# A change to a kernel

A Trainium2 kernel in raw Bass. Each change is traced through the code before it is run; then its result is given, and at the end why.

## The inputs

From the reference program:

~~~python
kernel_name = 'mk_decoder_postln_d1_seqx_r4_4ed880'
~~~

The reference program's inputs, by name, type and shape:

~~~text
x: float32 [4, 512, 512]
ctx_2048: float32 [4, 512, 512]
L0_attn_Wqkv: float32 [512, 1536]
L0_attn_bqkv: float32 [1536]
L0_attn_Wo: float32 [512, 512]
L0_attn_bo: float32 [512]
L0_xattn_w: float32 [512]
L0_xattn_u: float32 [512]
L0_ffn_gate_w: int32 [2048, 512]
L0_ffn_gate_scale: float32 [2048]
L0_ffn_up_w: int32 [2048, 512]
L0_ffn_up_scale: float32 [2048]
L0_ffn_down_w: int32 [512, 2048]
L0_ffn_down_scale: float32 [512]
~~~

## The kernel

This version passes the check below. Parts that the changes do not touch are left out, as marked.

~~~python
from contextlib import ExitStack
import concourse.bass as bass
from concourse import mybir
ALU = mybir.AluOpType
ACT = mybir.ActivationFunctionType
F32 = mybir.dt.float32
F16 = mybir.dt.float16
BF16 = mybir.dt.bfloat16
B, S, D, NH, HD, I = 4, 512, 512, 16, 32, 2048
P = 128
T = S // P
NG = B * T
NHG = 4 * NG
IT = I // P
WS = 64.0
SC = 1.0 / (float(HD) ** 0.5 * WS * WS)
EPS = 1e-5
EOFF = {0: 0, 1: 128, 2: 384, 3: 768}
FBANK = (0, 1, 2, 3, 4)
TRI = ((2,), (1, 3), (0,))
TOFF = {0: 0, 1: 512, 3: 896, 2: 1024}
TBASE = {0: 1024, 1: 512, 2: 0}
CHUNKS = ((0, 128), (512, 640), (1024, 1536), (128, 512), (640, 1024))
# ... lines 24 to 36 stand in the diff
    def __init__(self):
        self.order, self.slot, self.held_back, self.place = [], 0, [], {}
        self.bank, self.before, self.unfinished = {}, {}, set()
        self.owner = {k: None for k in range(8)}
        self.turns = {k: 0 for k in range(8)}
        self.n_units = 0
    def add(self, *piece):
        self.place[piece] = len(self.order)
        self.order.append(piece)
    def late(self, slots, task):
        self.held_back.append((self.slot + slots, task))
        self.held_back.sort(key=lambda x: x[0])
    def tick(self):
        self.slot += 1
        while self.held_back and self.held_back[0][0] <= self.slot:
            self.held_back.pop(0)[1]()
    def flush(self, until=None):
        while self.held_back and until not in self.place:
            self.held_back.pop(0)[1]()
    def unit(self, *piece, pool=GBANK):
        def emptied(k):
            last = self.owner[k]
            never = (2 if last in self.unfinished else 1) << 30
            return (self.place.get(EMPTIED[last[0]](*last[1:]), never) if last else -1, self.turns[k])
        k = min(pool, key=emptied)
        if self.owner[k]:
            self.flush(EMPTIED[self.owner[k][0]](*self.owner[k][1:]))
        self.n_units += 1
# ... lines 65 to 70 stand in the diff
    "later": lambda b: ("suf", b),
    "pv": lambda n: ("t2", n),
    "sv": lambda n: ("t1", n),
    "spread": lambda n, which: ("t3", n) if which else ("eb", n),
    "wo": lambda b, t: ("r1", b, t),
# ... lines 76 to 86 stand in the diff
    add, late, tick = tt.add, tt.late, tt.tick
    def qk_units(n):
        def part(kind, p):
            if p == 0:
                tt.unit("qk", n, kind)
                tt.unfinished.add(("qk", n, kind))
            add("qk", n, kind, p)
            if p == 2:
                tt.unfinished.discard(("qk", n, kind))
                late(1, lambda: add("high", n, kind))
                late(2, lambda: low(kind))
        def low(kind):
            add("low", n, kind)
            add("put", n, kind)
            if kind == "k":
                late(0, lambda: add("stack", n))
        return [lambda kind=kind, p=p: part(kind, p) for kind in "qk" for p in range(3)]
    def v_units(b):
        def part(t, p):
# ... lines 106 to 109 left out
            if p == 2:
                tt.unfinished.discard(("v", b, t))
                late(1, lambda: add("vtake", b, t))
                if t == T - 1:
                    late(4, later)
        def later():
            tt.unit("later", b)
            add("later", b)
            late(1, lambda: add("suf", b))
        return [lambda t=t, p=p: part(t, p) for t in range(T) for p in range(3)]
    def wo_units(b):
        def part(t, p):
            if p == 0:
                tt.flush(("ol", 4 * b + 3))
                tt.unit("wo", b, t)
                tt.unfinished.add(("wo", b, t))
            add("wo", b, t, p)
            if p == 2:
                tt.unfinished.discard(("wo", b, t))
                late(1, lambda: residual(t))
        def residual(t):
            add("r1", b, t)
            if t == T - 1:
                add("rstd", 0, b, 0, T)
                late(1, lambda: add("norm", 0, b, 0, T))
        return [lambda t=t, p=p: part(t, p) for t in range(T) for p in range(3)]
# ... lines 136 to 139 left out
        add("score", H, i)
    def weigh(H, i):
        add("weigh", H, i)
        late(2, lambda: add("exp", H, i))
    def turn(H, item):
# ... lines 145 to 151 stand in the diff
        if which == 0:
            late(1, lambda: add("eb", n))
    def normed(n, hold):
        def first():
            add("t1", n)
            add("t2", n)
        tt.unfinished.discard(("pv", n))
        late(2, first)
        return lambda: (late(1, lambda: add("t3", n)), late(1 + hold, lambda: add("oh", n)),
                        late(4 + hold, lambda: add("ol", n)))
    def wkv(b, c):
        def ek():
            if b or c:
                tt.flush(("divide", *divmod(T * b + c - 1, T), T - 1))
            add("ek", b, c)
        tt.flush(("norm", 0, b, 0, T))
        tt.unit("x1t", b, c)
        add("x1t", b, c)
        late(1, ek)
        late(2, lambda: add("scan_q", b, c))
        late(3, lambda: add("scan_p", b, c))
        for k in range(T):
            late(4 + k, lambda k=k: add("divide", b, c, k))
    def yt(b, t):
        def residual():
            add("r2", b, t)
            if t == T - 1:
                add("rstd", 1, b, 0, T)
                late(1, lambda: add("norm", 1, b, 0, T))
                if b + 1 < B:
                    add("load_ct", b + 1)
        tt.flush(("divide", b, T - 1, T - 1))
        tt.unit("yt", b, t)
        add("yt", b, t)
        late(3, residual)
    def x2t(b, c):
        tt.flush(("norm", 1, b, 0, T))
        tt.unit("x2t", b, c)
        add("x2t", b, c)
        add("x2h", b, c)
        add("x2l", b, c)
    def gu_parts(b, it, pools):
        def part(p):
            name = "gate" if p < 2 else "up"
            if p % 2 == 0:
                tt.unit(name, b, it, pool=pools[p // 2])
                tt.unfinished.add((name, b, it))
            add(name, b, it, p % 2)
            if p % 2:
# ... lines 201 to 207 stand in the diff
                add("hl", b, it)
        return [lambda p=p: part(p) for p in range(4)]
    def gu(b, it):
        for u in gu_parts(b, it, (FBANK, FBANK)):
            u()
    def y(b, t):
# ... lines 214 to 218 left out
        late(1, lambda: last(b, t))
# ... lines 220 to 232 left out
    tick()
    tick()
    add("split_w", 3)
    add("split_w", 4)
    for u in v_units(0):
        u()
        tick()
    for i in (3, 2, 1, 0):
        score(0, i)
        weigh(0, i)
        tick()
    extra = {}
    def at(n, slot, *piece):
        extra.setdefault((n, slot), []).append(piece)
    at(1, 1, "load_second")
    at(1, 6, "small")
    at(2, WOS, "split_wo")
    for k in range(T):
        at(3, 3, "load_f", "wu", k)
    for b in range(B):
        at(b + 1, 3, "load_rest", b)
# ... lines 254 to 273 stand in the diff
    rest = {}
    def finish(n, slot):
        g = (n + 1) % T
        s0 = NSLOT[g]
        if slot == s0:
# ... lines 279 to 282 left out
        if slot == s0 + SP2:
            spread(n, 1)
            rest[n]()
    for n in range(NG):
        b, g = divmod(n, T)
        qs = qk_units(n + 2) if n + 2 < NG else []
        if n == 0:
            todo = [(qk_units(1), 0, 6), (qs, 9, 16)]
        elif g == T - 1:
            vs = v_units(b + 1) if b + 1 < B else []
# ... lines 293 to 301 stand in the diff
            todo = [(wos[WCUT2:], W2, W3), (qs, QOFF, 16)]
        else:
            todo = [(qs, QOFF, 16)]
        per = [[] for _ in range(16)]
        for units, s0, s1 in todo:
            for k, u in enumerate(units):
                per[s0 + k * (s1 - s0) // len(units)].append(u)
        for slot in range(16):
            h, k = divmod(slot, 4)
            H = 4 * n + h
            tick()
            if H + 1 < NHG:
                score(H + 1, 3 - k)
            if n and slot == PVS:
                tt.unit("pv", n - 1)
                tt.unfinished.add(("pv", n - 1))
                add("pv", n - 1)
            if slot_turn[k] and H >= slot_turn[k][0]:
                turn(H - slot_turn[k][0], slot_turn[k][1])
            if H + 1 < NHG:
                weigh(H + 1, 3 - k)
            if n:
                finish(n - 1, slot)
            for u in per[slot]:
                u()
            for what, *a in extra.get((n, slot), ()):
# ... lines 328 to 334 left out
        late(1, lambda n=n: add("expand", n))
    for k in range(T):
        add("load_f", "wd", k)
    turn(NHG - 1, 2)
    tt.unit("pv", NG - 1)
    add("pv", NG - 1)
    spread(NG - 1, 0)
    tt.unit("sv", NG - 1)
    add("sv", NG - 1)
    rest[NG - 1] = normed(NG - 1, 0)
    tick()
    spread(NG - 1, 1)
# ... lines 347 to 384 stand in the diff
    def __init__(self, e):
        self.e, self.had = e, {}
    def wait_ge(self, sem, value):
        if self.had.get(id(sem), 0) < value:
            self.had[id(sem)] = value
            self.e.wait_ge(sem, value)
def decoder_layer(nc, xT, x, ctxT, wqkv, bqk, bv, wo, bo, wcol, ucol, gateT, gsc, upT, usc, downT, dsc,
                  cmask, ccnt, clt, out):
    with ExitStack() as ctx:
        build(nc, ctx, xT, x, ctxT, wqkv, bqk, bv, wo, bo, wcol, ucol, gateT, gsc, upT, usc, downT, dsc,
              cmask, ccnt, clt, out)
def build(nc, ctx, xT, x, ctxT, wqkv, bqk, bv, wo, bo, wcol, ucol, gateT, gsc, upT, usc, downT, dsc,
          cmask, ccnt, clt, out):
    def sb(stack, name, shape, dt):
        return stack.enter_context(nc.sbuf_tensor(name, shape, dt))
    wu = sb(ctx, "wu", [P, T, I], F16)
# ... lines 401 to 407 stand in the diff
    SUF = sb(ctx, "suf", [P, B, 16], F32)
    CNT, CLIP = sb(ctx, "cnt", [P, 16], F32), sb(ctx, "clip", [P, T], F32)
    BO = sb(ctx, "bo", [P, D], F32)
    DS = BO
    BQK, BV = sb(ctx, "bqk", [P, 8], F32), sb(ctx, "bv", [P, T], F32)
    WC, UC = sb(ctx, "wc", [P, T], F32), sb(ctx, "uc", [P, T], F32)
    EW, NMU, MU2 = sb(ctx, "ew", [P, T], F32), sb(ctx, "nmu", [P, T], F32), sb(ctx, "mu2", [P, T], F32)
    GS, US, GT, CC = (sb(ctx, n, [P, IT], F32) for n in ("gs", "us", "gt", "cc"))
    NT, HALF = sb(ctx, "nt", [P, 1], F32), sb(ctx, "half", [P, T], F32)
    NM, DEN, EM, D2 = (sb(ctx, n, [P, 4, 16], F32) for n in ("nm", "den", "em", "d2"))
    ST, MV = sb(ctx, "st", [P, 12, T, 6], F32), sb(ctx, "mv", [P, 12, T, 2], F32)
    VE, RS = sb(ctx, "ve", [P, 12, T], F32), sb(ctx, "rs", [P, 12, T], F32)
    with ExitStack() as a:
        wqh, wql = sb(a, "wqh", [P, T, 3 * D], F16), sb(a, "wql", [P, T, 3 * D], F16)
        QS, KS = sb(a, "qs", [P, 2, 4, S], F16), sb(a, "ks", [P, 2, 4, S], F16)
        XT = sb(a, "xt", [P, 2, S], F32)
        xh, xl = sb(a, "xh", [P, T, S], F16), sb(a, "xl", [P, T, S], F16)
        HILO = {"q": sb(a, "qhl", [P, 2, S], F16), "k": sb(a, "khl", [P, 2, S], F16)}
        VV = sb(a, "v", [P, 2, T, D], F32)
        EE = sb(a, "ee", [P, 7 * 1280], F32)
        RX, EX, EB = (sb(a, n, [P, S], F32) for n in ("rx", "ex", "eb"))
        oh, ol = sb(a, "oh", [P, T, S], F16), sb(a, "ol", [P, T, S], F16)
    with ExitStack() as f:
        wg = sb(f, "wg", [P, T, I], F16)
        RINGS = [(sb(f, f"th{k}", [P, S], F32), sb(f, f"hf{k}", [P, S], F32)) for k in (0, 1)]
        wd = sb(f, "wd", [P, IT, D], F16)
        x2h, x2l = sb(f, "x2h", [P, 2, T, S], F16), sb(f, "x2l", [P, 2, T, S], F16)
        HS = [(sb(f, f"hh{it}", [P, S], BF16), sb(f, f"hl{it}", [P, S], F16)) for it in range(IT)]
        sb(f, "pad1", [P, 15 * 256], F32)
        RINGS.append((sb(f, "th2", [P, S], F32), sb(f, "hf2", [P, S], F32)))
        YS = sb(f, "ys", [P, 2, D], F32)
    E = [EE[:, k * 1280:(k + 1) * 1280] for k in range(3)]
    ET = [EE[:, (k + 3) * 1280:(k + 4) * 1280] for k in range(4)]
    STG = EE[:, 0:T * 3 * D].rearrange("p (k n) -> p k n", k=T)
    PSB = ctx.enter_context(nc.psum_tensor("psb", [P, 8, 512], F32))
    SCR = nc.dram_tensor("parts", (NG, 2, 2, P, S), F16).ap()
# ... lines 444 to 446 left out
    WF = {"wu": (wu, upT), "wg": (wg, gateT), "wd": (wd, downT)}
    const_of = {"ident": (IDENT[:], cmask[:, S:S + P]), "mask": (MASK[:], cmask[:, 0:S]), "cnt": (CNT[:], ccnt[:, 0:16]),
                "clip": (CLIP[:], ccnt[:, 16:20]), "lt": (LT[:], clt), "bv": (BV[:], bv), "bo": (BO[:], bo),
                "wc": (WC[:], wcol), "uc": (UC[:], ucol), "gs": (GS[:], gsc), "us": (US[:], usc)}
    tt = timetable()
    bank, before = tt.bank, tt.before
    sems = {}
    def sem(name):
        if name not in sems:
            sems[name] = ctx.enter_context(nc.semaphore("s_" + name))
        return sems[name]
    count, done = {}, {}
    for name, *a in tt.order:
        if name in ("qk", "v", "wo", "gate", "up") and a[-1] != (1 if name in ("gate", "up") else 2):
            continue
        key = (name, a[0]) if name == "zero" else (name, "qk".index(a[1])) if name == "put" else name
        count[key] = count.get(key, 0) + 1
        a = a[:-1] if name in ("qk", "v", "wo", "gate", "up") else a
        done[(name, *a)] = count[key]
    def by(name, *a):
        return sem(name), done[(name, *a)]
# ... lines 468 to 475 left out
    def by_stack(n, kind):
        return sem(f"stack{kind}{n % 2}"), 64 * (n // 2 + 1)
    def by_norm(kind, b, t):
        return sem(f"norm{kind}"), 4 * b + t + 1
    def by_zero(name, k):
        return sem("zero_" + name), k + 1
# ... lines 482 to 488 left out
    def ring(b, it):
        z = b * IT + it
        return RINGS[z % 2 if z < EARLY else (z - EARLY) % 3]
    def ring_had(b, it):
        z = b * IT + it
        return max([k + 1 for k in range(z) if ring(0, k) is ring(b, it)], default=0)
    def parts_of(w):
        return [(c, a0, a1) for c, (a0, a1) in enumerate(CHUNKS) if a0 <= w < a1][0]
    def staged(b, k):
        return CT[:, k, :] if b == 0 and k >= 2 else XT[:, k % 2, :]
    block = ctx.enter_context(nc.Block())
    @block.tensor
    def _(e):
# ... lines 502 to 505 left out
        def qk(n, kind, p):
            b, g = divmod(n, T)
            c0 = (0 if kind == "q" else D) + g * P
            bk = bank["qk", n, kind]
# ... lines 510 to 515 left out
            for k in range(T):
                mm = e.matmul(PSB[:, bk, :], wt[:, k, c0:c0 + P], xt[:, k, :], start=(p == 0 and k == 0),
# ... lines 518 to 520 left out
        def v(b, t, p):
            bk = bank["v", b, t]
# ... lines 523 to 528 left out
            for k in range(T):
                mm = e.matmul(PSB[:, bk, :], xt[:, k, t * P:(t + 1) * P], wt[:, k, 2 * D:3 * D],
# ... lines 531 to 533 left out
        def later(b):
            bk = bank["later", b]
# ... lines 536 to 538 left out
            for g in range(T):
                for j in range(1, T):
                    mm = e.matmul(PSB[:, bk, 4 * g:4 * g + 4], VV[:, b % 2, j, g * P:(g + 1) * P],
                                  LT[:, P + 4 * j:P + 4 * j + 4], start=(j == 1), stop=(j == T - 1))
            mm.then_inc(sem("later"), 1)
        def score(H, i):
            n, h = divmod(H, 4)
            sl, w = n % 2, P * (i + 1)
            emptied(("score", H, i))
            pe.wait_ge(*by_stack(n, "q"))
            pe.wait_ge(*by_stack(n, "k"))
            e.matmul(PSB[:, bank["score", H, i], 0:w], QS[:, sl, h, i * P:(i + 1) * P], KS[:, sl, h, 0:w],
                     start=True, stop=True).then_inc(sem("score"), 1)
        def turn(H, item):
            bk, base = bank["turn", H, item], TBASE[item]
            blocks = [(j, i) for j in TRI[item] for i in range(j, T)]
            emptied(("turn", H, item))
            pe.wait_ge(*by("exp", H, min(i for _, i in blocks)))
            pe.wait_ge(*by_consts())
            for j, i in blocks:
                o = TOFF[j] - base + (i - j) * P
                mm = e.transpose(PSB[:, bk, o:o + P], E[H % 3][:, EOFF[i] + j * P:EOFF[i] + (j + 1) * P], IDENT[:])
            mm.then_inc(sem("turn"), 1)
        def pv(n):
            b, g = divmod(n, T)
# ... lines 564 to 569 stand in the diff
                    mm = e.matmul(PSB[32 * h:32 * h + 32, bk, j * P:S],
                                  VV[:, b % 2, j, g * P + 32 * h:g * P + 32 * h + 32],
                                  ET[h][:, TOFF[j]:TOFF[j] + (T - j) * P], start=(j == 0), stop=(j == T - 1))
            mm.then_inc(sem("pv"), 1)
        def sv(n):
            b, g = divmod(n, T)
# ... lines 576 to 578 left out
            for j in range(T):
                mm = e.matmul(PSB[:, bank["sv", n], j * P:(j + 1) * P], VV[:, b % 2, j, g * P:(g + 1) * P], LT[:, 0:P],
                              start=True, stop=True)
            mm.then_inc(sem("sv"), 1)
        def spread(n, which):
            emptied(("spread", n, which))
            pe.wait_ge(sem("rx" if which else "ex"), n + 1)
            src = RX if which else EX
            for i in range(T):
                mm = e.transpose(PSB[:, bank["spread", n, which], i * P:(i + 1) * P], src[:, i * P:(i + 1) * P], IDENT[:])
            mm.then_inc(sem(f"spread{which}"), 1)
        def wo_part(b, t, p):
            bk = bank["wo", b, t]
# ... lines 592 to 597 left out
            for k in range(T):
                mm = e.matmul(PSB[:, bk, :], ot[:, k, t * P:(t + 1) * P], wt[:, k, :], start=(p == 0 and k == 0),
# ... lines 600 to 602 left out
        def flip(name, b, k, src):
            for c in range(T):
                mm = e.transpose(PSB[:, bank[name, b, k], c * P:(c + 1) * P], src(c), IDENT[:])
            mm.then_inc(sem(name), 1)
        def gate_up(name, b, it, half):
            bk, wt, s = bank[name, b, it], wg if name == "gate" else wu, b % 2
            if half == 0:
# ... lines 610 to 612 left out
                pe.wait_ge(*by_zero("wg", T - 1))
                pe.wait_ge(*by_zero("wu", T - 1))
            for k in (2 * half, 2 * half + 1):
                for xt in (x2h, x2l):
                    mm = e.matmul(PSB[:, bk, :], wt[:, k, it * P:(it + 1) * P], xt[:, s, k, :],
                                  start=(k == 0 and xt is x2h), stop=(k == T - 1 and xt is x2l))
            if half:
                mm.then_inc(sem(name), 1)
# ... lines 621 to 628 stand in the diff
                mm = e.matmul(PSB[:, bk, :], HS[it][1][:, t * P:(t + 1) * P], wd[:, it, :], start=False,
                              stop=(it == IT - 1))
            mm.then_inc(sem("y"), 1)
        for name, *a in tt.order:
            if name == "qk":
# ... lines 634 to 640 left out
            elif name == "turn":
                turn(*a)
            elif name == "pv":
                pv(*a)
# ... lines 645 to 655 left out
            elif name == "yt":
                b, t = a
                emptied(("yt", b, t))
                pe.wait_ge(sem("y2"), 4 * b + 4)
                flip("yt", b, t, lambda c: CT[:, c, t * P:(t + 1) * P])
            elif name == "x2t":
                b, c = a
                emptied(("x2t", b, c))
                pe.wait_ge(*by_norm(1, b, T - 1))
                flip("x2t", b, c, lambda t: X[b][:, t, c * P:(c + 1) * P])
            elif name in ("gate", "up"):
# ... lines 667 to 670 left out
    def _(e):
# ... lines 672 to 678 left out
        def split_w(c):
            a0, a1 = CHUNKS[c]
            act.wait_ge(sem(f"w{c}"), 16)
            e.activation(wqh[:, :, a0:a1], STG[:, :, a0:a1], ACT.Copy, scale=WS).then_inc(sem("wh"), 1)
        def high(n, kind):
            col = BQK[:, T * "qk".index(kind) + n % T:T * "qk".index(kind) + n % T + 1]
# ... lines 685 to 688 left out
            e.activation(HILO[kind][:, 0, :], PSB[:, bank["qk", n, kind], :], ACT.Identity,
                         bias=col).then_inc(sem("high"), 1)
        def vtake(b, t):
            act.wait_ge(*by("v", b, t))
            if b >= 2:
                act.wait_ge(*by("pv", 4 * b - 5))
                act.wait_ge(*by("sv", 4 * b - 5))
            e.activation(VV[:, b % 2, t, :], PSB[:, bank["v", b, t], :], ACT.Copy,
                         scale=1.0 / WS).then_inc(sem("vtake"), 1)
        def exp(H, i):
            n, h = divmod(H, 4)
            col, dst = 4 * h + i, E[H % 3][:, EOFF[i]:EOFF[i] + P * (i + 1)]
            act.wait_ge(*by("weigh", H, i))
            e.activation(dst, dst, ACT.Exp, bias=NM[:, n % 4, col:col + 1], scale=-1.0,
                         accum_out=DEN[:, n % 4, col:col + 1]).then_inc(sem("exp"), 1)
        def et(H, item):
            n, h = divmod(H, 4)
            base, width = TBASE[item], P * sum(T - j for j in TRI[item])
            act.wait_ge(*by("turn", H, item))
            if n:
                act.wait_ge(*by("pv", n - 1))
            else:
                act.wait_ge(*by_split_w(len(CHUNKS) - 1))
            e.activation(ET[h][:, base:base + width], PSB[:, bank["turn", H, item], 0:width],
                         ACT.Copy).then_inc(sem("et"), 1)
        def emx(n):
            act.wait_ge(*by("weigh", 4 * n + 3, 0))
            act.wait_ge(sem("nt"), 1)
            e.activation(EM[:, n % 4, :], NM[:, n % 4, :], ACT.Exp, bias=NT[:, 0:1]).then_inc(sem("emx"), 1)
        def eb(n):
# ... lines 719 to 721 left out
            e.activation(EB[:], PSB[:, bank["spread", n, 0], :], ACT.Copy).then_inc(sem("eb"), 1)
        def o_high(n):
            b, g = divmod(n, T)
            act.wait_ge(*by("t3", n))
            if b:
                act.wait_ge(*by("wo", b - 1, T - 1))
            e.activation(oh[:, g, :], EB[:], ACT.Identity, bias=BV[:, g:g + 1]).then_inc(sem("oh"), 1)
# ... lines 729 to 743 stand in the diff
                act.wait_ge(*by("up", b - 2, IT - 1))
            if b == 0:
                act.wait_ge(*by("qk", NG - 1, "k"))
                act.wait_ge(*by("v", B - 1, T - 1))
            elif b == 1:
                act.wait_ge(*by_put(NG - 1, "q"))
                act.wait_ge(*by_put(NG - 1, "k"))
# ... lines 751 to 761 stand in the diff
                act.wait_ge(*by("y", b - 1, T - 1))
            elif it >= 4:
                act.wait_ge(*by("pv", NG - 1))
                act.wait_ge(*by("sv", NG - 1))
                act.wait_ge(*by("et", NHG - 1, 2))
            e.activation(HS[it][0][:], ring(b, it)[1][:], ACT.Copy).then_inc(sem("hh"), 1)
        for name, *a in tt.order:
# ... lines 769 to 778 left out
            elif name == "et":
                et(*a)
# ... lines 781 to 786 left out
            elif name == "split_wo":
                act.wait_ge(sem("wo_in"), 16)
                e.activation(woh[:], CT[:], ACT.Copy, scale=WS).then_inc(sem("woh"), 1)
            elif name == "small":
                act.wait_ge(*by_consts2())
                e.activation(EW[:], WC[:], ACT.Exp).then_inc(sem("ew"), 1)
            elif name == "ek":
                ek(*a)
            elif name == "x2h":
                x2_high(*a)
            elif name == "th":
                th(*a)
# ... lines 799 to 801 left out
    def _(e):
        dve = Waiting(e)
        def split_w(c):
            a0, a1 = CHUNKS[c]
            dve.wait_ge(sem("wh"), c + 1)
            for k in range(T):
                e.scalar_tensor_tensor(out=wql[:, k, a0:a1], in0=STG[:, k, a0:a1], scalar=WS, in1=wqh[:, k, a0:a1],
                                       op0=ALU.mult, op1=ALU.subtract).then_inc(sem("wl"), 1)
        def low(n, kind):
            col = BQK[:, T * "qk".index(kind) + n % T:T * "qk".index(kind) + n % T + 1]
            dve.wait_ge(*by("high", n, kind))
            e.scalar_tensor_tensor(out=HILO[kind][:, 1, :], in0=PSB[:, bank["qk", n, kind], :], scalar=col,
                                   in1=HILO[kind][:, 0, :], op0=ALU.add, op1=ALU.subtract).then_inc(sem("low"), 1)
        def weigh(H, i):
            n, h = divmod(H, 4)
            w, col = P * (i + 1), 4 * h + i
            dve.wait_ge(*by("score", H, i))
            dve.wait_ge(*by_consts())
            if H >= 3:
                dve.wait_ge(*by("turn", H - 3, 2))
            else:
                dve.wait_ge(*by_split_w(len(CHUNKS) - 1))
            e.tensor_tensor_reduce(E[H % 3][:, EOFF[i]:EOFF[i] + w], PSB[:, bank["score", H, i], 0:w],
                                   MASK[:, S - w:S], -SC, CLIP[:, i:i + 1], ALU.add, ALU.min,
                                   NM[:, n % 4, col:col + 1]).then_inc(sem("weigh"), 1)
# ... lines 827 to 832 stand in the diff
            dve.wait_ge(*by("eb", n))
            dve.wait_ge(*by("suf", b))
            for i in range(T):
                cut = slice(i * P, (i + 1) * P)
                op = e.scalar_tensor_tensor(out=EB[:, cut], in0=PSB[:, bank["sv", n], cut],
                                            scalar=SUF[:, b, 4 * g + i:4 * g + i + 1], in1=EB[:, cut], op0=ALU.add,
                                            op1=ALU.mult)
            op.then_inc(sem("t1"), 1)
            dve.wait_ge(*by("t1", n))
            dve.wait_ge(*by("pv", n))
            e.tensor_tensor(EB[:], PSB[:, bank["pv", n], :], EB[:], ALU.add).then_inc(sem("t2"), 1)
        def t3(n):
            dve.wait_ge(*by("t2", n))
            dve.wait_ge(sem("spread1"), n + 1)
            e.tensor_tensor(EB[:], EB[:], PSB[:, bank["spread", n, 1], :], ALU.mult).then_inc(sem("t3"), 1)
# ... lines 848 to 858 left out
        def r1(b, t):
            dve.wait_ge(*by("wo", b, t))
            dve.wait_ge(sem("xb"), 4 * b + t + 1)
            e.scalar_tensor_tensor(out=X[b][:, t, :], in0=PSB[:, bank["wo", b, t], :], scalar=1.0 / WS,
                                   in1=X[b][:, t, :], op0=ALU.mult, op1=ALU.add).then_inc(sem("r1"), 1)
            stats(0, b, t, "r1")
        def r2(b, t):
            dve.wait_ge(*by("yt", b, t))
            dve.wait_ge(*by_norm(0, b, t))
            e.tensor_tensor(X[b][:, t, :], PSB[:, bank["yt", b, t], :], X[b][:, t, :], ALU.add).then_inc(sem("r2"), 1)
# ... lines 869 to 873 left out
        def norm(kind, b, t0, t1):
            z = 4 * kind + b
            dve.wait_ge(*by("rstd", kind, b, t0, t1))
            for t in range(t0, t1):
                e.tensor_scalar(X[b][:, t, :], X[b][:, t, :], MV[:, z, t, 0:1], RS[:, z, t:t + 1], ALU.subtract,
                                ALU.mult).then_inc(sem(f"norm{kind}"), 1)
        def scan_q(b, c):
# ... lines 881 to 883 left out
            e.tensor_tensor(EKV[:], EK[:], CT[:, c, :], ALU.mult).then_inc(sem("ekv"), 1)
            dve.wait_ge(sem("ew"), 1)
            if z:
                dve.wait_ge(sem("den"), z)
            e.tensor_tensor_scan(QS_[:, 1:S + 1], EW[:, c:c + 1].broadcast_to([P, S]), EK[:], 0.0, ALU.mult,
                                 ALU.add).then_inc(sem("scan_q"), 1)
        def scan_p(b, c):
            z = T * b + c
            dve.wait_ge(sem("ekv"), z + 1)
            if z:
                dve.wait_ge(sem("num"), z)
            e.tensor_tensor_scan(PS[:, 1:S + 1], EW[:, c:c + 1].broadcast_to([P, S]), EKV[:], 0.0, ALU.mult,
                                 ALU.add).then_inc(sem("scan_p"), 1)
# ... lines 897 to 903 stand in the diff
            e.tensor_scalar(dst[:, k, :], dst[:, k, :], -128.0, None, ALU.add).then_inc(sem("zero_" + name), 1)
        def x2_low(b, c):
            s = b % 2
            dve.wait_ge(*by("x2h", b, c))
            e.scalar_tensor_tensor(out=x2l[:, s, c, :], in0=PSB[:, bank["x2t", b, c], :], scalar=WS, in1=x2h[:, s, c, :],
                                   op0=ALU.mult, op1=ALU.subtract).then_inc(sem("x2l"), 1)
        def aa(b, it):
            dve.wait_ge(*by("th", b, it))
            th = ring(b, it)[0]
            e.scalar_tensor_tensor(out=th[:], in0=th[:], scalar=1.0,
# ... lines 914 to 925 stand in the diff
            dve.wait_ge(*by("y", b, t))
            dve.wait_ge(*by("ol", NG - 1))
            dve.wait_ge(sem("ds"), 16)
            if j >= 2:
                dve.wait_ge(sem("r3"), j - 1)
            e.tensor_tensor(YS[:, j % 2, :], PSB[:, bank["y", b, t], :], DS[:], ALU.mult).then_inc(sem("yd"), 1)
        def r3(b, t):
            j = b * T + t
            dve.wait_ge(*by("yd", b, t))
            dve.wait_ge(*by("x2t", b, T - 1))
            e.tensor_tensor(X[b][:, t, :], YS[:, j % 2, :], X[b][:, t, :], ALU.add).then_inc(sem("r3"), 1)
            stats(2, b, t, "r3")
        for name, *a in tt.order:
            if name == "split_w":
                split_w(*a)
            elif name == "scale_bqk":
                dve.wait_ge(sem("bqk"), 16)
                e.tensor_scalar(BQK[:], BQK[:], WS, None, ALU.mult).then_inc(sem("scale_bqk"), 1)
            elif name == "low":
                low(*a)
            elif name == "suf":
                dve.wait_ge(*by("later", a[0]))
                e.tensor_copy(SUF[:, a[0], :], PSB[:, bank["later", a[0]], 0:16]).then_inc(sem("suf"), 1)
            elif name == "weigh":
# ... lines 950 to 955 stand in the diff
                t3(*a)
            elif name == "ol":
                o_low(*a)
            elif name == "split_wo":
                dve.wait_ge(sem("woh"), 1)
                for k in range(T):
                    e.scalar_tensor_tensor(out=wol[:, k, :], in0=CT[:, k, :], scalar=WS, in1=woh[:, k, :], op0=ALU.mult,
                                           op1=ALU.subtract).then_inc(sem("wol"), 1)
            elif name == "small":
                dve.wait_ge(*by_consts2())
# ... lines 966 to 971 stand in the diff
                r1(*a)
            elif name == "r2":
                r2(*a)
            elif name == "rstd":
# ... lines 976 to 984 left out
            elif name == "zero":
                zero(*a)
            elif name == "x2l":
                x2_low(*a)
            elif name == "aa":
                aa(*a)
# ... lines 991 to 997 left out
    def _(e):
# ... lines 999 to 1002 left out
        def emx(n):
# ... lines 1004 to 1006 left out
            e.tensor_tensor(D2[:, r, :], EM[:, r, :], CNT[:], ALU.mult).then_inc(sem("d2a"), 1)
# ... lines 1008 to 1010 left out
        def widened(src, n):
            v = src[:, n % 4, :].rearrange("p (h i) -> p i h", h=4)
            return v.unsqueeze(3).broadcast_to([P, T, 4, 32])
        def expand(n):
# ... lines 1015 to 1017 left out
            e.tensor_scalar(EX[:].rearrange("p (i h r) -> p i h r", i=T, h=4), widened(EM, n), 1.0, 0.0, ALU.mult,
# ... lines 1019 to 1022 left out
            e.tensor_scalar(RX[:].rearrange("p (i h r) -> p i h r", i=T, h=4), widened(D2, n), 1.0, 0.0, ALU.mult,
                            ALU.add).then_inc(sem("rx"), 1)
        def rstd(kind, b, t0, t1):
            z = 4 * kind + b
            pool.wait_ge(sem("ve"), done["rstd", kind, b, t0, t1])
            pool.wait_ge(sem("half"), 1)
            e.tensor_tensor(RS[:, z, t0:t1], VE[:, z, t0:t1], HALF[:, t0:t1], ALU.pow).then_inc(sem("rstd"), 1)
        def scan_q(b, c):
# ... lines 1031 to 1041 stand in the diff
            e.tensor_tensor(CT[:, c, :], CT[:, c, :], PS[:, 0:S], ALU.add).then_inc(sem("num"), 1)
        def divide(b, c, k):
            z = T * b + c
# ... lines 1045 to 1055 stand in the diff
                pool.wait_ge(*by("score", NHG - 1, 0))
            e.dma_start(dst[:, m * k:m * k + m, :],
                        src.rearrange("(k p) n -> p k n", p=P)[:, m * k:m * k + m, :]).then_inc(sem(f"{name}_in{k}"), 16)
        def hl(b, it):
            pool.wait_ge(*by("hh", b, it))
            e.tensor_tensor(HS[it][1][:], ring(b, it)[1][:], HS[it][0][:], ALU.subtract).then_inc(sem("hl"), 1)
        e.memset(NT[:], -10000.0).then_inc(sem("nt"), 1)
        for name, *a in tt.order:
# ... lines 1064 to 1075 left out
            elif name == "small":
                e.memset(HALF[:], -0.5).then_inc(sem("half"), 1)
                e.memset(PS[:, 0:1], 0.0).then_inc(sem("edge"), 1)
                e.memset(QS_[:, 0:1], 0.0).then_inc(sem("edge"), 1)
            elif name == "rstd":
# ... lines 1081 to 1087 stand in the diff
                scan_p(*a)
            elif name == "divide":
                divide(*a)
            elif name == "load_f":
                load_f(*a)
# ... lines 1093 to 1095 left out
    def _(e):
        sp = Waiting(e)
        def load_x(b, k):
# ... lines 1099 to 1102 left out
            e.dma_start(staged(b, k), xTk[k, :, b * S:(b + 1) * S]).then_inc(sem(f"xt{k}"), 16)
# ... lines 1104 to 1116 left out
        for name, *a in tt.order:
# ... lines 1118 to 1140 left out
            elif name == "load_second":
# ... lines 1142 to 1145 left out
                e.dma_start(CT[:], wo.rearrange("(k p) n -> p k n", p=P)).then_inc(sem("wo_in"), 16)
            elif name == "load_ct":
                b = a[0]
                if b:
                    sp.wait_ge(*by("yt", b - 1, T - 1))
                else:
                    sp.wait_ge(sem("wol"), T)
                e.dma_start(CT[:], ctxT.rearrange("(c p) t -> p c t", p=P)[:, :, b * S:(b + 1) * S]).then_inc(sem("ct"), 16)
            elif name == "load_ds":
                sp.wait_ge(sem("xb"), 4 * B)
# ... lines 1156 to 1160 left out
        sp.wait_ge(sem("out"), 16 * B * T)
def constants():
    import numpy as np
    s, t = np.arange(P), np.arange(P)[:, None]
    cmask = np.zeros((P, S + P), np.float32)
    cmask[:, S - P:S] = np.where(s > t, -1e30, 0.0)
    cmask[:, S:] = np.eye(P)
    ccnt = np.zeros((P, 20), np.float32)
    for i in range(T):
        masked = S - 1 - (P * i + np.arange(P))
# ... lines 1171 to 1178 left out
def kernel(x, ctx_2048, L0_attn_Wqkv, L0_attn_bqkv, L0_attn_Wo, L0_attn_bo, L0_xattn_w, L0_xattn_u,
# ... lines 1180 to 1187 left out
    x = np.asarray(x).reshape(B * S, D)
    bqkv = np.asarray(L0_attn_bqkv)
    cmask, ccnt, clt = constants()
    ins = {
        "xT": c(x.T), "x": c(x), "ctxT": c(np.asarray(ctx_2048).reshape(B * S, D).T),
# ... lines 1193 to 1195 left out
        "gateT": c(np.asarray(L0_ffn_gate_w).T), "gs": cols(L0_ffn_gate_scale, IT),
        "upT": c(np.asarray(L0_ffn_up_w).T), "us": cols(L0_ffn_up_scale, IT),
# ... lines 1198 to 1203 left out
    for name, a in ins.items():
        arrays[f"in_{name}"] = a
        args.append(nc.dram_tensor(f"in_{name}", a.shape, mybir.dt.from_np(a.dtype), kind="ExternalInput").ap())
    args.append(nc.dram_tensor("out_0", (B * S, D), F32, kind="ExternalOutput").ap())
    decoder_layer(nc, *args)
    r = run(nc, [arrays], core_ids=[0])
    return r.results[0]["out_0"].reshape(B, S, D)
~~~

## The check

Each version is built for the chip and then run in the instruction-level simulator with its race detector on. The run must end, and the outputs must be finite and agree with the reference within bounds. A version can fail by a data race, a semaphore race, a deadlock, NaN or inf, wrong values, a read of memory that it has not written, or a refusal by the build. The simulator fills memory that was never written with NaN and refuses most reads of bytes that still belong to an earlier tile.

## Change 1, to the kernel above

~~~diff
--- before.py
+++ after.py
@@ -24,13 +24,15 @@
 SBANK, TBANK, GBANK = (0, 1, 2), (3, 4), (5, 6, 7)
 CONSTS = ("ident", "mask", "cnt", "clip", "lt", "bv")
 CONSTS2 = ("bo", "wc", "uc", "gs", "us")
-X2IT, WOIT = (12, 13, 14, 15), 5
-WKV2, WKV3 = ((0, 4), (0, 11), (0, 14), (1, 1)), ((1, 8), (1, 12), (1, 15), (2, 2))
-YT2, YT3 = [(1, 4 + t) for t in range(4)], [(2, 6 + t) for t in range(4)]
-PVS, WKVS = 2, ((2, 6), (2, 15), (3, 4), (3, 10))
+PVS = 2
+WKV_AT = {(0, 0): (6, 6), (0, 1): (6, 14), (0, 2): (7, 6), (0, 3): (7, 13), (1, 0): (13, 4), (1, 1): (14, 4), (1, 2): (15, 2)}
+WKV_IN = {(1, 3): (0, 6), (2, 0): (0, 16), (2, 1): (0, 18), (2, 2): (1, 2), (2, 3): (1, 6), (3, 0): (1, 16),
+          (3, 1): (1, 18), (3, 2): (2, 2), (3, 3): (2, 6)}
+YT_IN, X2_IN, WO_IN, ZERO_IN = (10, 11, 12, 13), (16, 16, 17, 17), (6, 7, 8, 9), 7
+COPIES_ON_DVE = (0, 1, 2, 3, 4, 5, 8, 9, 10, 11, 12)
 VCUT, WCUT, WCUT2 = 12, 3, 12
 QOFF, V0, V1, U0, U1, U2, W0, W1, W2, W3 = 11, 2, 11, 3, 4, 13, 3, 12, 0, 6
-EARLY, E0, YTS, ZPS, WOS, X2S, WGS = 4, 6, 2, 2, 4, 6, 4
+EARLY, E0, YTS, ZPS, WOS, X2S, ZGS = 4, 9, 2, 2, 4, 6, 3
 XLOAD, XSPLIT = (14, 15, 18, 19), (1, 2, 5, 6)
 NSLOT, SP2, HOLD = (3, 1, 1, 1), 3, 11
 class Timetable:
@@ -65,6 +67,10 @@
         self.turns[k] = self.n_units
         self.bank[piece], self.before[piece], self.owner[k] = k, self.owner[k], piece
         return k
+def early(b, it):
+    return b == 0 and it < EARLY
+def on_dve(H, item):
+    return item == 0 and H // 4 in COPIES_ON_DVE
 EMPTIED = {
     "qk": lambda n, kind: ("low", n, kind),
     "v": lambda b, t: ("vtake", b, t),
@@ -76,11 +82,11 @@
     "x1t": lambda b, c: ("ek", b, c),
     "yt": lambda b, t: ("r2", b, t),
     "x2t": lambda b, c: ("x2l", b, c),
-    "gate": lambda b, it: ("aa", b, it),
+    "gate": lambda b, it: ("aa" if early(b, it) else "th", b, it),
     "up": lambda b, it: ("hf", b, it),
     "y": lambda b, t: ("yd", b, t),
     "score": lambda H, i: ("weigh", H, i),
-    "turn": lambda H, item: ("et", H, item),
+    "turn": lambda H, item: ("et2" if on_dve(H, item) else "et", H, item),
 }
 def timetable():
     tt = Timetable()
@@ -145,7 +151,7 @@
         tt.unit("turn", H, item, pool=TBANK[n_turn[0] % 2:][:1])
         n_turn[0] += 1
         add("turn", H, item)
-        late(0, lambda: add("et", H, item))
+        late(0, lambda: add("et2" if on_dve(H, item) else "et", H, item))
     def spread(n, which):
         tt.unit("spread", n, which)
         add("spread", n, which)
@@ -201,7 +207,8 @@
                 tt.unfinished.discard((name, b, it))
             if p == 1:
                 add("th", b, it)
-                add("aa", b, it)
+                if early(b, it):
+                    add("aa", b, it)
             if p == 3:
                 add("hf", b, it)
                 add("hh", b, it)
@@ -254,20 +261,18 @@
         at(b + 3, 8, "add_bo", b)
     for k in range(T):
         at(7, 4 * k + ZPS, "zero", "wu", k)
+    for piece, place in WKV_AT.items():
+        at(*place, "wkv", *piece)
+    for t in range(T):
+        at(8, YTS + (14 - YTS) * t // 3, "yt", 0, t)
     for b in range(B - 1):
-        m = 4 * (b + 1)
-        if b < B - 2:
-            for c, (g, slot) in enumerate(WKVS):
-                at(m + g, slot, "wkv", b, c)
-            for t in range(T):
-                at(m + 4, YTS + (14 - YTS) * t // 3, "yt", b, t)
         for k in range(T):
             at(4 * b + 1 + XLOAD[k] // 16, XLOAD[k] % 16, "load_x", b + 1, k)
             at(4 * b + 2, XSPLIT[k], "split_x", b + 1, k)
     for k in range(T):
-        at(NG - 2, WGS + 3 * k, "load_f", "wg", k)
+        at(NG - 2, X2S, "load_f", "wg", k)
         at(NG - 2, X2S + 3 * k, "x2t", 0, k)
-        at(NG - 1, k, "zero", "wg", k)
+        at(NG - 1, ZGS + 2 * k, "zero", "wg", k)
     at(8, 0, "load_ds")
     calls = {"wkv": wkv, "yt": yt, "x2t": x2t}
     slot_turn = ((1, 2), None, (0, 0), (0, 1))
@@ -293,9 +298,12 @@
             todo = [(vs[:VCUT], V0, V1), (qs, V1, 16)]
             if b == B - 1:
                 todo = [([u for it in range(EARLY) for u in gu_parts(0, it, (GBANK, GBANK))], E0, 16)]
+        elif b == B - 1:
+            wos = wo_units(b - 1) if g == 0 else wos
+            todo = [(qs, QOFF if g else U1, 16), (wos[(0, 0, 4)[g]:(0, 4, 12)[g]], 1, QOFF)]
         elif g == 0:
             wos = wo_units(b - 1)
-            todo = [(vs[VCUT:], U0, U1), (qs, U1, U2), (wos[:WCUT], U2, 16)]
+            todo = [(qs, U1, U2), (wos[:WCUT], U2, 16)]
         elif g == 1 and b:
             todo = [(wos[WCUT:WCUT2], W0, W1), (qs, W1, 16)]
         elif g == 2 and b:
@@ -347,38 +355,30 @@
     rest[NG - 1]()
     tick()
     wo3 = wo_units(B - 1)
-    ffn = {}
-    for c in range(T):
-        ffn.setdefault(WKV2[c], []).append(lambda c=c: wkv(2, c))
-        ffn.setdefault(WKV3[c], []).append(lambda c=c: wkv(3, c))
-        ffn.setdefault(YT2[c], []).append(lambda c=c: yt(2, c))
-        ffn.setdefault(YT3[c], []).append(lambda c=c: yt(3, c))
-        for b in (1, 2, 3):
-            ffn.setdefault((b - 1, X2IT[c]), []).append(lambda b=b, c=c: x2t(b, c))
-    for it in range(EARLY, IT):
-        gu(0, it)
-        tick()
-        if it - WOIT in range(T):
-            for u in wo3[3 * (it - WOIT):][:3]:
+    beside = {}
+    for piece, place in WKV_IN.items():
+        beside.setdefault(place, []).append(lambda piece=piece: wkv(*piece))
+    for t in range(T):
+        beside.setdefault((0, WO_IN[t]), []).extend(wo3[3 * t:3 * t + 3])
+        for b in range(1, B):
+            beside.setdefault((b - 1, YT_IN[t]), []).append(lambda b=b, t=t: yt(b, t))
+            beside.setdefault((b - 1, X2_IN[t]), []).append(lambda b=b, t=t: x2t(b, t))
+    for b in range(B):
+        for it in range(0 if b else EARLY, IT):
+            gu(b, it)
+            tick()
+            if b == 0 and 0 <= it - ZERO_IN < IT // 2:
+                add("zero", "wd", 2 * (it - ZERO_IN))
+                add("zero", "wd", 2 * (it - ZERO_IN) + 1)
+            for u in beside.get((b, it), ()):
                 u()
-        if it >= 8:
-            add("zero", "wd", 2 * it - 16)
-            add("zero", "wd", 2 * it - 15)
-        for u in ffn.get((0, it), ()):
-            u()
-        tick()
-    for b in range(B):
-        if b:
-            for it in range(IT):
-                gu(b, it)
-                tick()
-                for u in ffn.get((b, it), ()):
-                    u()
-                tick()
+            tick()
         for t in range(T):
             y(b, t)
-            tick()
-            tick()
+            for u in beside.get((b, IT + t), ()):
+                u()
+            for _ in range(4):
+                tick()
     tt.flush()
     return tt
 class Waiting:
@@ -401,7 +401,9 @@
     woh, wol = sb(ctx, "woh", [P, T, D], F16), sb(ctx, "wol", [P, T, D], F16)
     X = [sb(ctx, f"x{b}", [P, T, D], F32) for b in range(B)]
     CT = sb(ctx, "ct", [P, T, S], F32)
-    EK, EK2, EKV = (sb(ctx, n, [P, S], F32) for n in ("ek", "ek2", "ekv"))
+    EK, EKV = (sb(ctx, n, [P, S], F32) for n in ("ek", "ekv"))
+    EK2S = [sb(ctx, f"ek2_{k}", [P, S], F32) for k in (0, 1)]
+    G2, C2 = (sb(ctx, n, [P, IT], F32) for n in ("g2", "c2"))
     PS, QS_ = sb(ctx, "ps", [P, S + 1], F32), sb(ctx, "qs_", [P, S + 1], F32)
     MASK, IDENT = sb(ctx, "mask", [P, S], F32), sb(ctx, "ident", [P, P], F32)
     LT = sb(ctx, "lt", [P, P + 16], F32)
@@ -564,6 +566,8 @@
             bk = bank["pv", n]
             emptied(("pv", n))
             pe.wait_ge(*by("et", 4 * n + 3, 2))
+            if on_dve(4 * n + 3, 0):
+                pe.wait_ge(*by("et2", 4 * n + 3, 0))
             pe.wait_ge(*by("vtake", b, T - 1))
             for j in range(T):
                 for h in range(4):
@@ -621,8 +625,8 @@
         def y(b, t):
             bk = bank["y", b, t]
             emptied(("y", b, t))
-            pe.wait_ge(*by_zero("wd", IT - 1))
             for it in range(IT):
+                pe.wait_ge(*by_zero("wd", it))
                 pe.wait_ge(*by("hh", b, it))
                 e.matmul(PSB[:, bk, :], HS[it][0][:, t * P:(t + 1) * P], wd[:, it, :], start=(it == 0), stop=False)
                 pe.wait_ge(*by("hl", b, it))
@@ -729,15 +733,15 @@
         def ek(b, c):
             z = T * b + c
             act.wait_ge(*by("x1t", b, c))
-            act.wait_ge(sem("small"), 4)
+            act.wait_ge(sem("small"), 6)
             if z:
                 act.wait_ge(sem("scan_q"), z)
                 act.wait_ge(sem("ekv"), z)
             src = PSB[:, bank["x1t", b, c], :]
             e.activation(EK[:], src, ACT.Exp, bias=NMU[:, c:c + 1]).then_inc(sem("ek1"), 1)
-            if z:
-                act.wait_ge(sem("y2"), z)
-            e.activation(EK2[:], src, ACT.Exp, bias=MU2[:, c:c + 1]).then_inc(sem("ek"), 1)
+            if z >= 2:
+                act.wait_ge(sem("y2"), z - 1)
+            e.activation(EK2S[z % 2][:], src, ACT.Exp, bias=MU2[:, c:c + 1]).then_inc(sem("ek"), 1)
         def x2_high(b, c):
             act.wait_ge(*by("x2t", b, c))
             if b >= 2:
@@ -751,11 +755,15 @@
             e.activation(x2h[:, b % 2, c, :], PSB[:, bank["x2t", b, c], :], ACT.Copy, scale=WS).then_inc(sem("x2h"), 1)
         def th(b, it):
             act.wait_ge(*by("gate", b, it))
-            act.wait_ge(sem("small"), 4)
+            act.wait_ge(sem("small"), 6)
             if ring_had(b, it):
                 act.wait_ge(sem("hf"), ring_had(b, it))
-            e.activation(ring(b, it)[0][:], PSB[:, bank["gate", b, it], :], ACT.Tanh,
-                         scale=GT[:, it:it + 1]).then_inc(sem("th"), 1)
+            if early(b, it):
+                e.activation(ring(b, it)[0][:], PSB[:, bank["gate", b, it], :], ACT.Tanh,
+                             scale=GT[:, it:it + 1]).then_inc(sem("th"), 1)
+            else:
+                e.activation(ring(b, it)[0][:], PSB[:, bank["gate", b, it], :], ACT.Silu,
+                             scale=G2[:, it:it + 1]).then_inc(sem("th"), 1)
         def hh(b, it):
             act.wait_ge(*by("hf", b, it))
             if b:
@@ -827,6 +835,13 @@
         def expand(n):
             dve.wait_ge(sem("d2"), n + 1)
             e.reciprocal(D2[:, n % 4, :], D2[:, n % 4, :]).then_inc(sem("rec"), 1)
+        def turned(H, item):
+            n, h = divmod(H, 4)
+            base, width = TBASE[item], P * sum(T - j for j in TRI[item])
+            dve.wait_ge(*by("turn", H, item))
+            if n:
+                dve.wait_ge(*by("pv", n - 1))
+            e.tensor_copy(ET[h][:, base:base + width], PSB[:, bank["turn", H, item], 0:width]).then_inc(sem("et2"), 1)
         def t1_t2(n):
             b, g = divmod(n, T)
             dve.wait_ge(*by("sv", n))
@@ -897,7 +912,7 @@
         def divide(b, c, k):
             cut = slice(k * P, (k + 1) * P)
             dve.wait_ge(sem("den"), T * b + c + 1)
-            e.reciprocal(EK2[:, cut], EK2[:, cut]).then_inc(sem("rcp"), 1)
+            e.reciprocal(EK2S[c % 2][:, cut], EK2S[c % 2][:, cut]).then_inc(sem("rcp"), 1)
         def zero(name, k):
             dst = WF[name][0]
             dve.wait_ge(sem(f"{name}_in{k * T // dst.shape[1]}"), 16)
@@ -914,12 +929,13 @@
                                    in1=PSB[:, bank["gate", b, it], :], op0=ALU.add,
                                    op1=ALU.mult).then_inc(sem("aa"), 1)
         def hf(b, it):
-            th, half = ring(b, it)
-            dve.wait_ge(*by("aa", b, it))
+            gated, half = ring(b, it)
+            col = (CC if early(b, it) else C2)[:, it:it + 1]
+            dve.wait_ge(*by("aa" if early(b, it) else "th", b, it))
             dve.wait_ge(*by("up", b, it))
             if ring_had(b, it):
                 dve.wait_ge(sem("hl"), ring_had(b, it))
-            e.scalar_tensor_tensor(out=half[:], in0=th[:], scalar=CC[:, it:it + 1],
+            e.scalar_tensor_tensor(out=half[:], in0=gated[:], scalar=col,
                                    in1=PSB[:, bank["up", b, it], :], op0=ALU.mult, op1=ALU.mult).then_inc(sem("hf"), 1)
         def yd(b, t):
             j = b * T + t
@@ -950,6 +966,8 @@
                 weigh(*a)
             elif name == "expand":
                 expand(*a)
+            elif name == "et2":
+                turned(*a)
             elif name == "t1":
                 t1_t2(*a)
             elif name == "t3":
@@ -966,6 +984,8 @@
                 e.tensor_scalar(NMU[:], UC[:], 0.0, -1.0, ALU.max, ALU.mult).then_inc(sem("small"), 1)
                 e.tensor_scalar(MU2[:], UC[:], 0.0, None, ALU.min).then_inc(sem("small"), 1)
                 e.tensor_scalar(GT[:], GS[:], 0.5 / WS, None, ALU.mult).then_inc(sem("small"), 1)
+                e.tensor_scalar(G2[:], GS[:], 1.0 / WS, None, ALU.mult).then_inc(sem("small"), 1)
+                e.tensor_scalar(C2[:], US[:], 1.0 / WS, None, ALU.mult).then_inc(sem("small"), 1)
                 e.scalar_tensor_tensor(out=CC[:], in0=GS[:], scalar=0.5 / (WS * WS), in1=US[:], op0=ALU.mult,
                                        op1=ALU.mult).then_inc(sem("small"), 1)
             elif name == "r1":
@@ -1031,11 +1051,11 @@
             z = T * b + c
             pool.wait_ge(sem("one"), z + 1)
             pool.wait_ge(sem("ekv"), z + 1)
-            e.tensor_tensor(CT[:, c, :], EK2[:], CT[:, c, :], ALU.mult).then_inc(sem("c2"), 1)
+            e.tensor_tensor(CT[:, c, :], EK2S[c % 2][:], CT[:, c, :], ALU.mult).then_inc(sem("c2"), 1)
             pool.wait_ge(sem("c2"), z + 1)
             pool.wait_ge(sem("scan_q"), z + 1)
             pool.wait_ge(sem("edge"), 2)
-            e.tensor_tensor(EK2[:], EK2[:], QS_[:, 0:S], ALU.add).then_inc(sem("den"), 1)
+            e.tensor_tensor(EK2S[c % 2][:], EK2S[c % 2][:], QS_[:, 0:S], ALU.add).then_inc(sem("den"), 1)
         def scan_p(b, c):
             z = T * b + c
             pool.wait_ge(sem("scan_p"), z + 1)
@@ -1045,11 +1065,12 @@
             if k == T - 1:
                 pool.wait_ge(sem("num"), z + 1)
                 pool.wait_ge(sem("rcp"), 4 * z + 4)
-                e.tensor_tensor(CT[:, c, :], CT[:, c, :], EK2[:], ALU.mult).then_inc(sem("y2"), 1)
+                e.tensor_tensor(CT[:, c, :], CT[:, c, :], EK2S[c % 2][:], ALU.mult).then_inc(sem("y2"), 1)
         def load_f(name, k):
             dst, src = WF[name]
             m = dst.shape[1] // T
             if name == "wg":
+                pool.wait_ge(*by_stack(NG - 1, "k"))
                 pool.wait_ge(*by("qk", NG - 1, "k"))
                 pool.wait_ge(*by("v", B - 1, T - 1))
             elif name == "wd":
@@ -1081,7 +1102,7 @@
                 rstd(*a)
             elif name == "ek":
                 pool.wait_ge(*by("ek", *a))
-                e.memset(EK2[:, 0:1], 1.0).then_inc(sem("one"), 1)
+                e.memset(EK2S[a[1] % 2][:, 0:1], 1.0).then_inc(sem("one"), 1)
             elif name == "scan_q":
                 scan_q(*a)
             elif name == "scan_p":
~~~

### Trace

1. The diff in order.
- Constants: new WKV, yt, x2t and wo placements, `COPIES_ON_DVE`, `E0` 6→9, `ZGS`. `HOLD` stays 11.
- `early`, `on_dve` and `EMPTIED`: a gate bank is freed by `th` when not early, a turn bank by `et2` when copied on DVE.
- Timetable: `et2` pieces, `aa` only when early, wg loads and zeros moved, a new `b == B - 1` branch for `wos`, a rewritten FFN loop.
- Buffers: `EK2S` (two tiles), `G2`, `C2`.
- PE: `pv` waits `et2`; `y` waits `zero_wd` per `it`.
- ACT: `ek` on `EK2S`, `small` 4→6, Silu. DVE: `turned`, `hf` with `C2`, reciprocal on `EK2S`, two more `small` writes.
- Pool: `EK2S`, and wg loading waits `by_stack`.

2. Space. Persistent tiles: wu 16384, woh/wol 8192, X 32768, CT 8192, EK/EKV/EK2S 8192, PS/QS_ 4104, masks and LT 3136, BO 2048, G2/C2 128, the rest about 3.7 KB, so about 86828 bytes. Phase `a` gives 24576+16384+4096+8192+4096+16384+35840+6144+8192 = 123904, against 113664 for phase `f`. The total of 210732 lies under about 208 KiB with about 2 KB left; rounding of some twenty small tiles stays within that.

3. `EK2S`. Does trip z overwrite a tile in use? `act.wait_ge(sem("y2"), z - 1)` for z≥2 means trip z-2 has finished its last read; at z=2 it waits y2≥1. The index `c % 2` equals `z % 2` because T=4. Pool's memset waits `ek`, c2 waits `one`, den waits c2, rcp waits den, y2 waits rcp 4z+4. Closed.

4. `small` and Silu. The increments are NMU, MU2, GT, G2, C2, CC: six. ACT waits 6 before reading G2. DVE reads C2 after waiting `th`, which itself followed the wait of 6. Values: the gate PSUM carries WS, G2 = gs/WS, C2 = us/WS, so the product is silu(gs·g)·us·u. The early path keeps CC with `aa`. Closed.

5. `turned`. ET overlaps STG (EE columns 0..6143), and n=0 carries no split wait there. DVE's earlier `weigh(0, i)` holds `by_split_w(len(CHUNKS) - 1)`, and DVE split_w itself waited `wh`, so both readers are done. For n>0 it waits `pv(n-1)`. `pv` waits `et2(4n+3, 0)`, the last DVE copy of the group. Item 0 covers columns 1024..1279, 256 wide. A DVE read of PSUM into SBUF is legal. In the order, `pv(n-1)` (slot 2) precedes the turn of slot 2 and its `et2` (tick of slot 3). Closed.

6. wg. The loads sit at n=14 slot 6; `stack(15)` is emitted near n=14 slot 2, since the last qk(15) part is at n=13 slot 15, followed by high, low, put and stack. wg covers wqh and part of wql, whose readers qk(15) and v(3,3) are awaited. The zeros at n=15 slots 3, 5, 7, 9 and the first gate at slot 9: PE waits for zero 3, and DVE's work before that zero depends only on PE work earlier than the gate. No cycle there.

7. `y` and the FFN loop. `zero wd` runs from it=7 to 14, k=0..15 ascending; `by_zero("wd", it)` needs it+1. yt(1) at it 10..13 follows wkv(1,3) at it 6; x2t(1) and wkv(2,0) at (0,16) come after `load_ct(2)`, emitted about it 15. These close.

8. The moved wo units for b==B-1. The slices are `wos[(0, 0, 4)[g]:(0, 4, 12)[g]]` in slots 1 to 11: n=12 none, n=13 units 0..3, n=14 units 4..11. Slot of unit 4+k at n=14 is 1 + k*10//8, that is 1, 2, 3, 4, 6, 7, 8, 9. `wo(2, 3)` is units 9, 10, 11, so its three parts are at n=14 slots 7, 8 and 9. In the earlier version `wos[3:12]` ran in slots 3..11 of n=4b+1, so `wo(b-1, 3)` ended at n=13 slot 11.

9. Who waits on `wo(2, 3)`? In `o_high`: `if b: act.wait_ge(*by("wo", b - 1, T - 1))`. For n=12, b=3, ACT waits for `wo(2, 3)` because `oh[:, 0, :]` is still read by wo(2). Where is `oh(12)` in the order? `finish(12, slot)` runs in n=13 with g=1, `NSLOT[1]`=1, SP2=3, so `rest[12]()` fires at slot 4. It does `late(1 + hold, ... add("oh", n))`. The lines assigning `rest` in `finish` are left out, so the hold argument is not printed; the only printed constant for it is `HOLD = 11`. With 11 it fires 12 ticks later, at the tick opening n=14 slot 0; with 0, at n=13 slot 5. A flush can only pull it earlier. That is ahead of slots 7..9 of n=14. In the old timetable, n=14 slot 0 came after slot 11 of n=13, which fits 11 as a delay sized for the old placement.

10. Does ACT standing at `oh(12)` stop PE before `wo(2, 3)`? PE's order in n=14: slot 0 `turn(55, 2)`, slot 2 `pv(13)`, slot 3 `turn(56, 1)`, later slot 9 the last `wo(2, 3)` part. `pv(13)` waits `et(55, 2)`, an ACT piece emitted at the tick of slot 1, after `oh(12)`. `turn(56, 1)` waits `exp(56, 1)`: weigh at n=13 slot 14, exp two ticks on at n=14 slot 0, and `late` uses a stable sort, so `oh(12)`, registered earlier, precedes it.

11. ACT works through `tt.order` in sequence, and the Trainium skill states ScalarE is strict FIFO. So ACT waits at `oh(12)` for `wo(2, 3)`; PE waits at `pv(13)` for `et(55, 2)`; that copy stands behind `oh(12)` on ACT. The semaphore increment comes on the last wo part, which is behind `pv(13)` on PE, whose MATMULs the skill places in program order. Could another queue break the ring? Only PE increments `wo` and only ACT increments `et`. With hold 0 the ring is the same, met sooner.

12. Weighing. Steps 2 to 7 close, the step 2 margin being the narrowest. Steps 8 to 11 give a cycle that does not depend on timing, met around group 13 or 14, before any FFN result exists. The one reservation is the unseen hold expression: it would have to reach at least about 20 slots to escape. The forecast is that instructions on ACT and PE wait for each other for ever.

Verdict before the run: it deadlocks (chance of passing: 8 in 100).

### Result

The version deadlocked.

~~~text
DeadlockException: Deadlock detected!
simulate(): machine quiescent with 15 timeline(s) still parked — deadlock:
  Core 0: ACT waits for PE, PE waits for DVE, DVE waits for ACT.
  Core 0: ACT is stuck at I-6127 (Activation, kernel.py:732): s_wo (Sem133) is 9 and must be >= 12. PE I-2772 (Matmult, kernel.py:603) would add 1, but comes 32 instructions after I-2737, where PE is stuck; 6 more instructions would add to it.
  Core 0: PE is stuck at I-2737 (EventSemaphore, just before kernel.py:592): s_low (Sem105) is 31 and must be >= 32. DVE I-7685 (TensorScalarPtr, kernel.py:821)
~~~

## Trying a fix

Steps 9 to 11 found it: `s_wo` 9 of 12 is `oh(12)` awaiting `wo(2, 3)`. PE stops sooner, at a spread needing `low(15, "k")`, 32. Finish wo(2) in n=13. Likewise `aa(0, 0)` precedes zero wg 3 on DVE at n=15 slot 9, refuting step 6; start zeros at 2.

~~~diff
--- before.py
+++ after.py
@@ -33,5 +33,5 @@
 VCUT, WCUT, WCUT2 = 12, 3, 12
 QOFF, V0, V1, U0, U1, U2, W0, W1, W2, W3 = 11, 2, 11, 3, 4, 13, 3, 12, 0, 6
-EARLY, E0, YTS, ZPS, WOS, X2S, ZGS = 4, 9, 2, 2, 4, 6, 3
+EARLY, E0, YTS, ZPS, WOS, X2S, ZGS = 4, 9, 2, 2, 4, 6, 2
 XLOAD, XSPLIT = (14, 15, 18, 19), (1, 2, 5, 6)
 NSLOT, SP2, HOLD = (3, 1, 1, 1), 3, 11
@@ -301,5 +301,5 @@
         elif b == B - 1:
             wos = wo_units(b - 1) if g == 0 else wos
-            todo = [(qs, QOFF if g else U1, 16), (wos[(0, 0, 4)[g]:(0, 4, 12)[g]], 1, QOFF)]
+            todo = [(qs, QOFF if g else U1, 16), (wos if g == 1 else [], 1, QOFF)]
         elif g == 0:
             wos = wo_units(b - 1)
~~~

All twelve wo(2) parts now fall in slots 1 to 10 of n=13, before `oh(12)` at n=14 slot 0, so the wait points backwards in the order. The wg zeros fall at slots 2, 4, 6 and 8, before the first gate at 9. No buffer grows. The risks are the three banks shared with `pv`, `sv`, the spreads and `x1t(1, 0)`, and left-out waits in the FFN that no run has reached; these weigh modestly. Chance of passing: 80 in 100.

The patched version passed the check.

The run confirms that both edits together pass; the patched version was not run on a chip. Moving `wo(2)` cures the reported ring. The change from `ZGS` 3 to 2 follows from the printed order, but no run tested it alone. Given up is part of the new placement: group 14 now holds no wo parts. The place of `oh(12)` rests on a left-out line.

## Why change 1 failed

No ring of waits can close when every wait's producer stands earlier in the one timetable that all the in-order queues follow. Here ACT's wait at `oh(12)` pointed forward to `wo(2, 3)`. PE stood before that part, at a spread that waits for `low(15, "k")`; DVE's `low` waits for `high(15, "k")`, which stood behind `oh(12)` on ACT. With `HOLD` = 11, `high(15, "k")` and `oh(12)` fall due at the same tick, and `oh(12)` was queued first. Before the change, `wo(2, 3)` ended at group 13 slot 11, ahead of both. By the queue order that the Trainium skill states, a chip would hang as well (not run).

The trace in hindsight. Steps 8 to 10 decided it. Step 11's "PE waits at `pv(13)` for `et(55, 2)`" is false as the first stop: PE stood at a transpose of `spread`, and `pv(13)` comes later.

Step 6's "No cycle there" is false on the printed order, and step 12's "Steps 2 to 7 close" with it. Slot 9 runs parts 0 to 2 of `gu_parts(0, 0)` (k*7//16 = 0) before `extra`, so `aa(0, 0)` precedes `zero wg 3` (3 + 2*3 = slot 9) on DVE, while PE's gate waits for that zero. No run showed this second deadlock; in the patched version the last zero falls at slot 8.

Step 9's hold rested on a left-out line. The 31 of s_low shows that `high(15, "q")` ran before `oh(12)`, which excludes hold 0.

To carry over. When a static timetable moves a producer's units, compare their new slots with every in-order queue's wait for them. Within one slot, compare the order in which the loop emits pieces.
